# A change to a kernel

A Trainium2 kernel in raw Bass. Each change is traced through the code before it is run; then its result is given, and at the end why.

## The inputs

From the reference program:

~~~python
kernel_name = 'mk_xattn_seq_d2_seqx_r4_44d6f7'
~~~

The reference program's inputs, by name, type and shape:

~~~text
x: float32 [2, 512, 320]
ctx_768: float32 [2, 1024, 192]
L0_xattn_Wq: float32 [320, 320]
L0_xattn_Wk: float32 [192, 320]
L0_xattn_Wv: float32 [192, 320]
L0_xattn_Wq_ca: float32 [4, 320]
L0_xattn_Wk_ca: float32 [192, 320]
L0_xattn_Wv_ca: float32 [192, 320]
L0_xattn_Wout: float32 [320, 320]
L0_xattn_b_out: float32 [320]
L1_xattn_n1_g: float32 [320]
L1_xattn_n1_b: float32 [320]
L1_xattn_q1: float32 [320, 320]
L1_xattn_k1: float32 [320, 320]
L1_xattn_v1: float32 [320, 320]
L1_xattn_o1_w: float32 [320, 320]
L1_xattn_o1_b: float32 [320]
L1_xattn_n2_g: float32 [320]
L1_xattn_n2_b: float32 [320]
L1_xattn_q2: float32 [320, 320]
L1_xattn_k2: float32 [192, 320]
L1_xattn_v2: float32 [192, 320]
L1_xattn_o2_w: float32 [320, 320]
L1_xattn_o2_b: float32 [320]
L1_xattn_n3_g: float32 [320]
L1_xattn_n3_b: float32 [320]
L1_xattn_ff_w1: float32 [320, 2560]
L1_xattn_ff_b1: float32 [2560]
L1_xattn_ff_w2: float32 [1280, 320]
L1_xattn_ff_b2: float32 [320]
~~~

## The kernel

This version passes the check below. Parts that the changes do not touch are left out, as marked.

~~~python
import numpy as np
import concourse.bass as bass
from concourse import mybir
F32 = mybir.dt.float32
F32R = mybir.dt.float32r
ALU = mybir.AluOpType
ACT = mybir.ActivationFunctionType
AX = mybir.AxisListType
B, SQ, D = 2, 512, 320
SK, DC = 1024, 192
TOK = B * SQ
TT = TOK // 128
FTILES = [(0, 128), (128, 128), (256, 64)]
KF = len(FTILES)
CT, CP = 2, 96
NCA = 4
UQ = DC
H0, D0 = 8, 40
H1, D1 = 20, 16
FF = 4 * D
FT = FF // 128
EPS = 1e-5
RING = 4
PRING = 4
SLOTS = 4
SBANKS = (4, 5, 6)
W0, W1 = D0 + 2, D1 + 1
V0, V1 = H0 * W0 + 64 - W0, H1 * W1 + 32 - W1
OBANK = 7
# ... lines 30 to 51 left out
    def base(self, j):
        return 64 * (j % self.stack)
    def column(self, j, q):
        return (j % self.stack * self.inner + j // self.stack) * self.nqt + q
A_MAIN = Attention("main", H0, D0, 64, 1, SQ, 128, SK - NCA, 13)
A_CA = Attention("ca", H0, D0, 64, 1, UQ, 96, SQ, 10)
A_SELF = Attention("self", H1, D1, 32, 2, SQ, 128, SQ, 8)
A_CROSS = Attention("cross", H1, D1, 32, 2, SQ, 128, SK, 12)
class Group:
    def __init__(self, a, n, number):
        self.a, self.n, self.number = a, n, number
        self.turn = number % SLOTS
# ... lines 64 to 85 left out
    def pairs_to(self, i):
        return self.first_pair[i] + self.groups[i].a.kt * self.groups[i].a.pairs
    def chunks_at(self, s):
        reach = [s0 + self.groups[i].a.lead for s0, (i, t) in enumerate(self.steps[:s + 1])]
        before = max([self.lead - 1] + reach[:-1])
        return range(before + 1, max(before, reach[-1]) + 1)
    def chunk(self, c):
        if c < len(self.steps):
            i, t = self.steps[c]
            a = self.groups[i].a
            ended = i - 1 if t == 0 and i > 0 else None
            return ended, [(i, m) for m in range(t * a.per_step, (t + 1) * a.per_step)]
        return (len(self.groups) - 1 if c == len(self.steps) else None), []
S_FIRST = Stream("first", (A_MAIN, A_CA), 0)
S_SELF = Stream("self", (A_SELF,), 16)
S_CROSS = Stream("cross", (A_CROSS,), 26)
def build(nc, ins, out_dram):
    at = [16512]
    def place(name, shape, dt=F32, offset=None):
        size = int(np.prod(shape[1:])) * 4
        if offset is None:
            offset = at[0]
            at[0] += -(-size // 32) * 32
        return nc.alloc_sbuf_tensor_at(name, shape, dt, offset=offset)
    def region(size):
        start = at[0]
        at[0] += size
        return start
# ... lines 114 to 181 left out
    PS = nc.alloc_psum_tensor("PS", [128, 8, 512], F32)
    def dram(name, shape):
        return nc.dram_tensor(name, shape, F32, kind="Internal").ap()
# ... lines 185 to 189 left out
    def sem(name):
        count[0] += 1
        return nc.alloc_semaphore(name)
# ... lines 193 to 202 left out
    ALL_A, ALL_C, ALL_B = 16 * len(loads["a"]), 16 * len(loads["c"]), 16 * (len(loads["b"]) + 1)
    def rows_of(dst, b, m, c, n):
        f0, fn = FTILES[m]
        return dst[:, b * D + f0:b * D + f0 + fn, c:c + n].rearrange("t f n -> f t n")
    def feat_job(w, parts, ktiles, src, m, b, c, n, dst):
        f0, fn = FTILES[m]
        return dict(kind="s", mm=[(w[0:p, k, f0:f0 + fn], src(k, p)) for k, p in zip(range(ktiles), parts)],
                    m=fn, n=n, src=None, dst=rows_of(dst, b, m, c, n))
    XP = [128, 128, 64]
    CPS = [CP, CP]
    def x_cols(b):
        return lambda k, p: act_t[0:p, k, b * SQ:(b + 1) * SQ]
    def c_cols(b, c):
        return lambda k, p: ctx_t[0:p, k, b * SK + c:b * SK + c + 512]
    def v_job(mm, layer, dst, tile):
        return dict(kind="v", mm=mm, layer=layer, src=None, dst=dst[:, tile, :])
    C_FROM = 2 * B * KF
# ... lines 220 to 234 left out
    def second_jobs():
        jobs = []
        for b in range(B):
            for c in (0, 512):
                jobs += [feat_job(w_k2, CPS, CT, c_cols(b, c), m, b, c, 512, k2_d) for m in range(KF)]
            for t in range(8):
                jobs.append(v_job([(ctx_t[0:CP, k, b * SK + t * 128:b * SK + t * 128 + 128], w_v2[0:CP, k, :])
                                   for k in range(CT)], 1, v2c, b * 8 + t))
        return jobs
    def self_jobs():
        jobs = []
        for b in range(B):
            for m in range(KF):
                jobs.append(feat_job(w_s0, XP, KF, x_cols(b), m, b, 0, SQ, q1_d))
                jobs.append(feat_job(w_s1, XP, KF, x_cols(b), m, b, 0, SQ, k1_d))
        return jobs
    def self_value_jobs():
        jobs = []
        for b in range(B):
            for t in range(4):
                jobs.append(v_job([(act_t[0:p, k, (b * 4 + t) * 128:(b * 4 + t + 1) * 128], w_s2[0:p, k, :])
                                   for k, p in enumerate(XP)], 1, v1c, b * 4 + t))
        return jobs
    def cross_jobs():
        return [feat_job(w_s0, XP, KF, x_cols(b), m, b, 0, SQ, q2_d) for b in range(B) for m in range(KF)]
    class Projection:
        def __init__(self, name, jobs, banks=(0, 1, 2, 3), vbanks=(4, 5)):
# ... lines 262 to 278 left out
            self.padded = sem(name + "_padded") if nv else None
            if not ns:
                return
            self.high = sem(name + "_high")
            self.low = sem(name + "_low")
            self.stored = [sem(f"{name}_stored{s}") for s in range(RING)]
        def wait_stored(self, eng):
            for s in range(RING):
                n = len(range(s, self.ns, RING))
                if n:
                    eng.wait_ge(self.stored[s], 16 * n)
# ... lines 290 to 294 left out
    def share(ph, x, of):
        n = len(ph.jobs)
        return ph.jobs[x * n // of:(x + 1) * n // of]
    def split_bank(ph, j):
        return PS[0:j["m"], ph.banks[j["i"] % len(ph.banks)], 0:j["n"]]
    def value_bank(ph, j):
        return PS[:, ph.vbanks[j["i"] % 2], 0:D]
    def inputs_in(eng, ph, j):
        if ph is first and j["at"] == C_FROM:
            eng.wait_ge(loaded_c, ALL_C)
    def pe_projection(pe, ph, jobs=None):
        nb = len(ph.banks)
        for j in ph.jobs if jobs is None else jobs:
            inputs_in(pe, ph, j)
            if not j["mm"]:
                continue
            if j["kind"] == "s":
# ... lines 312 to 321 left out
    def heads_of(v, heads, w):
        return v[:, 0:heads * w].rearrange("p (h w) -> p h w", w=w)
# ... lines 324 to 343 left out
    def dve_projection(dve, ph, jobs=None):
        for j in ph.jobs if jobs is None else jobs:
            if j["kind"] == "s":
                i = j["i"]
                dve.wait_ge(ph.high, i + 1)
                nc.vector.tensor_tensor(split[0:j["m"], i % RING, 1, 0:j["n"]],
                                        split_bank(ph, j) if j["mm"] else j["src"],
                                        split[0:j["m"], i % RING, 0, 0:j["n"]].bitcast(F32),
                                        ALU.subtract).then_inc(ph.low, 1)
    def sp_projection(sp, ph, jobs=None):
        for j in ph.jobs if jobs is None else jobs:
            i = j["i"]
            if j["kind"] == "s":
                sp.wait_ge(ph.low, i + 1)
                sp.dma_start(j["dst"], split[0:j["m"], i % RING, :, 0:j["n"]].bitcast(F32)).then_inc(
                    ph.stored[i % RING], 16)
# ... lines 360 to 376 left out
    m_loaded = [sem(f"m_loaded{s}") for s in range(SLOTS)]
    first_ones, stack_ones, v1_set = sem("first_ones"), sem("stack_ones"), sem("v1_set")
    brought, m_brought = [0] * (2 * SLOTS), [0] * SLOTS
    for st in (S_FIRST, S_SELF, S_CROSS):
        for g in st.groups:
            if g.a is A_CA:
                g.place = g.n
                g.q_t = q_sl[g.n // 2][:, 512 * (g.n % 2):512 * (g.n % 2) + 512]
                g.k_t = k_sl[g.n // 2][:, 1024 * (g.n % 2):1024 * (g.n % 2) + 1024]
            else:
                s = g.number % SLOTS
                g.place = 2 * s
                g.q_t, g.k_t = q_sl[s][:, :], k_sl[s][:, :]
            brought[g.place] += 16 * 4 * g.a.stack
            m_brought[g.turn] += 16 * 2 * g.a.stack
            g.loads, g.m_loads = brought[g.place], m_brought[g.turn]
    def q_view(g):
        a = g.a
        return g.q_t[:, 0:a.inner * a.nq].rearrange("p (i n) -> p i n", i=a.inner)
    def k_view(g):
        a = g.a
        return g.k_t[:, 0:a.inner * a.row].rearrange("p (i n) -> p i n", i=a.inner)
    def sp_load_q(sp, g):
        a = g.a
        for e in range(a.stack):
            r0 = (g.n * a.stack + e) * a.d * a.inner
            both = a.qd[:, r0:r0 + a.d * a.inner, :].rearrange("s (d i) n -> s d (i n)", i=a.inner)
            f, w = a.base(e), a.inner * a.nq
            sp.dma_start(g.q_t[f:f + 2 * a.d, 0:w].bitcast(F32),
                         both[0].unsqueeze(1).to_broadcast([a.d, 2, w])).then_inc(q_loaded[g.place], 16)
            sp.dma_start(g.q_t[f + 2 * a.d:f + 3 * a.d, 0:w].bitcast(F32), both[1]).then_inc(q_loaded[g.place], 16)
    def sp_load_k(sp, g):
        a = g.a
        for e in range(a.stack):
            r0 = (g.n * a.stack + e) * a.d * a.inner
            both = a.kd[:, r0:r0 + a.d * a.inner, :].rearrange("s (d i) n -> s d (i n)", i=a.inner)
            f, w = a.base(e), a.inner * a.row
            sp.dma_start(g.k_t[f:f + 2 * a.d, 0:w].bitcast(F32),
                         both.rearrange("s d n -> d s n")).then_inc(q_loaded[g.place], 16)
            sp.dma_start(g.k_t[f + 2 * a.d:f + 3 * a.d, 0:w].bitcast(F32), both[0]).then_inc(q_loaded[g.place], 16)
    def sp_load_m(sp, st, i):
        g = st.groups[i]
        a = g.a
        sp.wait_ge(st.score_free, 3 + st.flip_use[i] + 1)
        cols = a.cols // a.stack
        for e in range(a.stack):
            for part in range(2):
                f = a.base(e) + a.rows + part
                sp.dma_start(g.q_t[f:f + 1, 0:cols * a.qt].bitcast(F32).rearrange("o (c n) -> o c n", n=a.qt),
                             msplit[e * cols:(e + 1) * cols, g.turn, part, 0:a.qt].bitcast(F32)).then_inc(
                    m_loaded[g.turn], 16)
    def sp_load(sp, st, i):
        sp_load_k(sp, st.groups[i])
        sp_load_q(sp, st.groups[i])
    def sp_first(sp):
        st = S_FIRST
        first.wait_stored(sp)
        sp.wait_ge(first_ones, 1)
        for i in range(SLOTS):
            sp_load(sp, st, i)
        for x in range(A_MAIN.kt + 1):
            sp_projection(sp, second, share(second, x, st.lead))
        sp_load_m(sp, st, 0)
        for x in range(A_MAIN.kt + 1, st.lead):
            sp_projection(sp, second, share(second, x, st.lead))
        nm = A_MAIN.groups
        for i in range(nm):
            sp_load_m(sp, st, i + 1)
            if i == nm - 1:
                sp_load_m(sp, st, nm + 1)
            sp.wait_ge(st.pair, st.pairs_to(i))
            if i + SLOTS < nm:
                sp_load(sp, st, i + SLOTS)
            else:
                c = nm + 2 * (i + SLOTS - nm)
                sp_load(sp, st, c)
                sp_load(sp, st, c + 1)
        for i in range(nm + 2, len(st.groups)):
            sp_load_m(sp, st, i)
    def sp_self(sp):
        st = S_SELF
        selfp.wait_stored(sp)
        sp.wait_ge(stack_ones, 1)
        for i in range(SLOTS - 1):
            sp_load(sp, st, i)
        sp_load_m(sp, st, 0)
        sp_load(sp, st, SLOTS - 1)
        for i in range(len(st.groups) - 1):
            sp_load_m(sp, st, i + 1)
            if i + SLOTS < len(st.groups):
                sp.wait_ge(st.pair, st.pairs_to(i))
                sp_load(sp, st, i + SLOTS)
    def sp_cross(sp):
        st, before = S_CROSS, S_SELF
        second.wait_stored(sp)
        for i in range(SLOTS):
            sp.wait_ge(before.pair, before.pairs_to(len(before.groups) - SLOTS + i))
            sp_load_k(sp, st.groups[i])
        sp_projection(sp, crossp)
        crossp.wait_stored(sp)
        for i in range(SLOTS):
            sp_load_q(sp, st.groups[i])
        sp_load_m(sp, st, 0)
        for i in range(len(st.groups) - 1):
            sp_load_m(sp, st, i + 1)
            if i + SLOTS < len(st.groups):
                sp.wait_ge(st.pair, st.pairs_to(i))
                sp_load(sp, st, i + SLOTS)
    def pe_attention(pe, st, side=None):
        pe.sem_inc(st.used, PRING)
        def item(i, m):
            g = st.groups[i]
            a = g.a
            j, q, c = a.items[m]
            k = st.item_use[i, m]
            if m == 0:
                pe.wait_ge(q_loaded[g.place], g.loads)
            pe.wait_ge(st.score_free, k + 1)
            c0, cn = a.chunks[c]
            f = a.base(j)
            nc.tensor.matmul(PS[0:a.qt, SBANKS[k % 3], 0:cn],
                             q_view(g)[f:f + a.rows, j // a.stack, q * a.qt:(q + 1) * a.qt],
                             k_view(g)[f:f + a.rows, j // a.stack, c0:c0 + cn],
                             start=True, stop=True).then_inc(st.score, 1)
        def flip(i):
            g = st.groups[i]
            a = g.a
            k = st.flip_use[i]
            pe.wait_ge(st.neg_ready, i + 1)
            pe.wait_ge(st.score_free, k + 1)
            nc.tensor.transpose(PS[0:a.cols, SBANKS[k % 3], 0:a.qt], negm[0:a.qt, g.turn, 0:a.cols],
                                ident[0:a.qt, 0:a.qt]).then_inc(st.score, 1)
        def maxima(chunks, part=0, of=1):
            for c in chunks:
                ended, items = st.chunk(c)
                for i, m in items[part * len(items) // of:(part + 1) * len(items) // of]:
                    item(i, m)
                if ended is not None and part == of - 1:
                    flip(ended)
        def scores(i, t, p):
            g = st.groups[i]
            a = g.a
            sz = a.size[t]
            if t == 0 and p == 0:
                pe.wait_ge(m_loaded[g.turn], g.m_loads)
            x = st.first_pair[i] + t * a.pairs + p
            pe.wait_ge(st.exp, x + 1)
            for half in range(2):
                j = 2 * p + half
                f = a.base(j)
                mm = nc.tensor.matmul(PS[0:sz, 2 * (x % 2) + half, 0:a.nq],
                                      k_view(g)[f:f + a.rows + 2, j // a.stack, t * 128:t * 128 + sz],
                                      q_view(g)[f:f + a.rows + 2, j // a.stack, :], start=True, stop=True)
            mm.then_inc(st.pair, 1)
        def values(i, t, p):
            g = st.groups[i]
            a = g.a
            sz, w = a.size[t], a.width
            if t == 0 and p == 0:
                pe.wait_ge(st.out_read, i + 1)
                if a is A_CA and g.n == 0:
                    pe.wait_ge(x_filled, TT)
            x = st.first_pair[i] + t * a.pairs + p
            pe.wait_ge(st.exp, x + 3)
            per = a.groups // B
            tile = g.n // per * (a.row // 128) + t
            for half in range(2):
                j = 2 * p + half
                h = g.n % per * a.g + j
                mm = nc.tensor.matmul(PS[w * j:w * j + w, OBANK, 0:a.nq],
                                      a.vc[0:sz, tile, a.vw * h:a.vw * h + w],
                                      probs[0:sz, x % PRING, half, 0:a.nq],
                                      start=(t == 0), stop=(t == a.kt - 1), tile_position=(0, w * j))
            mm.then_inc(st.used, 1)
        for x in range(st.lead):
            maxima([x])
            if side is not None:
                pe_projection(pe, side, share(side, x, st.lead))
        if side is not None:
            if side.ns:
                pe.wait_ge(side.low, side.ns)
            pe.wait_ge(side.padded, side.nv)
        one = st.groups[0].a.pairs == 1
        for s in range(2 if one else 1):
            for p in range(st.groups[0].a.pairs):
                scores(*st.steps[s], p)
        if one:
            for s in range(0, len(st.steps), 2):
                for u in (s, s + 1):
                    if u + 2 < len(st.steps):
                        scores(*st.steps[u + 2], 0)
                    maxima(st.chunks_at(u))
                values(*st.steps[s], 0)
                values(*st.steps[s + 1], 0)
        else:
            for s in range(len(st.steps)):
                for p in range(2):
                    if s + 1 < len(st.steps):
                        scores(*st.steps[s + 1], p)
                    maxima(st.chunks_at(s), p, 2)
                for p in range(2):
                    values(*st.steps[s], p)
    def act_attention(act, st):
        act.sem_inc(st.exp, 2)
        x = 0
        for i, t in st.steps:
            a = st.groups[i].a
            for p in range(a.pairs):
                act.wait_ge(st.pair, x + 1)
                act.wait_ge(st.used, x + 1)
                nc.scalar.activation(probs[0:a.size[t], x % PRING, :, 0:a.nq],
                                     PS[0:a.size[t], 2 * (x % 2):2 * (x % 2) + 2, 0:a.nq],
                                     ACT.Exp, scale=a.scale).then_inc(st.exp, 1)
                x += 1
    def dve_attention(dve, st, side=None):
        dve.sem_inc(st.score_free, 3)
        dve.sem_inc(st.out_read, 1)
        def negate(i):
            g = st.groups[i]
            a = g.a
            nch = len(a.chunks)
            dve.wait_ge(st.score_free, 3 + st.item_use[i, len(a.items) - 1] + 1)
            nc.vector.tensor_reduce(negm[0:a.qt, g.turn, 0:a.cols],
                                    maxp[0:a.qt, g.turn, 0:a.cols * nch].rearrange("p (c k) -> p c k", k=nch),
                                    AX.X, ALU.max, negate=True).then_inc(st.neg_ready, 1)
        def reduce(i, m):
            g = st.groups[i]
            a = g.a
            j, q, c = a.items[m]
            k = st.item_use[i, m]
            dve.wait_ge(st.score, k + 1)
            o = a.column(j, q) * len(a.chunks) + c
            nc.vector.tensor_reduce(maxp[0:a.qt, g.turn, o:o + 1], PS[0:a.qt, SBANKS[k % 3], 0:a.chunks[c][1]],
                                    AX.X, ALU.max).then_inc(st.score_free, 1)
        def halve(i):
            g = st.groups[i]
            a = g.a
            k = st.flip_use[i]
            dve.wait_ge(st.score, k + 1)
            src = PS[0:a.cols, SBANKS[k % 3], 0:a.qt]
            nc.vector.tensor_copy(msplit[0:a.cols, g.turn, 0, 0:a.qt], src).then_inc(st.m_high, 1)
            dve.wait_ge(st.m_high, i + 1)
            nc.vector.tensor_tensor(msplit[0:a.cols, g.turn, 1, 0:a.qt], src,
                                    msplit[0:a.cols, g.turn, 0, 0:a.qt].bitcast(F32),
                                    ALU.subtract).then_inc(st.score_free, 1)
        def maxima(chunks, normalising=None):
            for c in chunks:
                ended, items = st.chunk(c)
                if ended is not None:
                    negate(ended)
                for n, (i, m) in enumerate(items):
                    if n == 1 and normalising is not None:
                        normalise(*normalising)
                        normalising = None
                    reduce(i, m)
                if ended is not None:
                    halve(ended)
            if normalising is not None:
                normalise(*normalising)
        def normalise(i, part):
            g = st.groups[i]
            a = g.a
            n = a.nq // 32
            view = turned[:, 0:a.nq].rearrange("p (b r) -> p b r", r=32)
            if part == 0:
                dve.wait_ge(st.used, PRING + st.pairs_to(i))
                if i > 0:
                    before = st.groups[i - 1]
                    dve.wait_ge(before.a.out_done, before.n + 1)
                nc.vector.transpose(turned[:, 0:a.nq], PS[:, OBANK, 0:a.nq]).then_inc(st.out_read, 1)
            elif part == 1:
                dve.wait_ge(st.out_read, i + 2)
                nc.vector.reciprocal(recip[:, 0:n], view[:, :, 0]).then_inc(st.norm, 1)
            elif part == 2:
                dve.wait_ge(st.norm, 2 * i + 1)
                nc.vector.tensor_tensor(view, view, recip[:, 0:n].rearrange("p (b o) -> p b o", o=1)
                                        .to_broadcast([128, n, 32]), ALU.mult).then_inc(st.norm, 1)
            elif part == 3:
                dve.wait_ge(st.norm, 2 * i + 2)
                nc.vector.transpose(a.dest[:, g.n, 0:a.nq], turned[:, 0:a.nq]).then_inc(a.out_done, 1)
        for x in range(st.lead):
            maxima([x])
            if side is not None:
                dve_projection(dve, side, share(side, x, st.lead))
        for s, (i, t) in enumerate(st.steps):
            maxima(st.chunks_at(s), normalising=(i - 1, t) if t < 4 and i > 0 else None)
        for part in range(4):
            normalise(len(st.groups) - 1, part)
    x_blank, x_filled = sem("x_blank"), sem("x_filled")
    def pool_blank(v, heads, w, ones):
        nc.gpsimd.memset(v[:, :, heads * w:], 0.0)
        for c in ones:
            o = nc.gpsimd.memset(v[:, :, 0:heads * w].rearrange("p t (h w) -> p t h w", w=w)[:, :, :, c:c + 1], 1.0)
        return o
    def pool_x_values(pool):
        pool.wait_ge(first.low, first.ns)
        pool_blank(vxc, H0, W0, (0, 32)).then_inc(x_blank, 1)
        pool.wait_ge(x_blank, 1)
        pool.wait_ge(loaded_x, 16)
        for t in range(TT):
            v, o = resid[:, t, :].rearrange("p (h d) -> p h d", d=D0), heads_of(vxc[:, t, :], H0, W0)
            nc.gpsimd.tensor_copy(o[:, :, 1:32], v[:, :, 0:31])
            nc.gpsimd.tensor_copy(o[:, :, 33:42], v[:, :, 31:40]).then_inc(x_filled, 1)
        pool.wait_ge(x_filled, TT)
    def pool_rows_first(pool):
        for s in range(SLOTS):
            m = nc.gpsimd.memset(k_sl[s][96:128, :].bitcast(F32), 1.0)
        m.then_inc(first_ones, 1)
        pool.wait_ge(first_ones, 1)
    def pool_rows_stacked(pool):
        st = S_FIRST
        pool.wait_ge(st.used, PRING + st.all_pairs)
        pool_blank(v1c, H1, W1, (0,)).then_inc(v1_set, 1)
        pool.wait_ge(v1_set, 1)
        for s in range(SLOTS):
            for f in (32, 96):
                m = nc.gpsimd.memset(k_sl[s][f:f + 32, :].bitcast(F32), 1.0)
        m.then_inc(stack_ones, 1)
        pool.wait_ge(stack_ones, 1)
    ca_prod, ca_evac = sem("ca_prod"), sem("ca_evac")
    ca_chain = sem("ca_chain")
    ca_ready = sem("ca_ready")
    def pe_ca_weights(pe):
        pe.wait_ge(first.low, first.ns)
        for b in range(B):
            for i, w in enumerate((w_kca, w_vca)):
                for m, (f0, fn) in enumerate(FTILES):
                    for k in range(CT):
                        c0 = b * SK + SK - NCA
                        mm = nc.tensor.matmul(PS[0:fn, 2 * b + i, 4 * m:4 * m + 4], w[0:CP, k, f0:f0 + fn],
                                              ctx_t[0:CP, k, c0:c0 + NCA], start=(k == 0), stop=(k == CT - 1))
                mm.then_inc(ca_prod, 1)
        pe.wait_ge(ca_evac, 4)
        for b in range(B):
            for m, (f0, fn) in enumerate(FTILES):
                mm = nc.tensor.matmul(PS[0:32, 2 * b, 0:D], vbd[0:fn, b, m, :, :].rearrange("p h t -> p (h t)"),
                                      w_s1[0:fn, m, :], start=(m == 0), stop=(m == KF - 1))
            mm.then_inc(ca_prod, 1)
    def dve_ca_weights(dve):
        for b in range(B):
            for i, dst in enumerate((kbd, vbd)):
                dve.wait_ge(ca_prod, 2 * b + i + 1)
                for m, (f0, fn) in enumerate(FTILES):
                    o = nc.vector.tensor_tensor(dst[0:fn, b, m, :, :],
                                                hmask[0:fn, m, :].rearrange("p (h t) -> p h t", t=NCA),
                                                PS[0:fn, 2 * b + i, 4 * m:4 * m + 4].rearrange(
                                                    "p (o t) -> p o t", o=1).to_broadcast([fn, H0, NCA]), ALU.mult)
                o.then_inc(ca_evac, 1)
        for b in range(B):
            dve.wait_ge(ca_prod, 4 + b + 1)
            nc.vector.tensor_copy(vw[:, b, :], PS[0:32, 2 * b, 0:D]).then_inc(ca_evac, 1)
    def pe_ca_tail(pe):
        for b in range(B):
            pe.wait_ge(A_CA.out_done, A_CA.groups)
            if b:
                pe.wait_ge(ca_ready, 5 * b)
            for m, (f0, fn) in enumerate(FTILES):
                for g in range(4):
                    mm = nc.tensor.matmul(PS[0:fn, m, 0:UQ], w_pad_b[:, g, f0:f0 + fn], ca_t[:, b * 4 + g, :],
                                          start=(g == 0), stop=(g == 3))
                mm.then_inc(ca_prod, 1)
            pe.wait_ge(ca_ready, 5 * b + 3)
            for h in range(2):
                for m, (f0, fn) in enumerate(FTILES):
                    mm = nc.tensor.matmul(PS[0:CP, 3, 32 * h:32 * h + 32], q2t[0:fn, m, 96 * h:96 * h + 96],
                                          kbd[0:fn, b, m, :, :].rearrange("p h t -> p (h t)"),
                                          start=(m == 0), stop=(m == KF - 1))
            mm.then_inc(ca_prod, 1)
            pe.wait_ge(ca_evac, 6 + 2 * b + 2)
            for h in range(2):
                mm = nc.tensor.matmul(PS[0:32, 4, 0:SQ], p3[:, b, h, :], onehot[:, h, :],
                                      start=(h == 0), stop=(h == 1))
            mm.then_inc(ca_prod, 1)
    def act_ca_tail(act):
        for b in range(B):
            for m, (f0, fn) in enumerate(FTILES):
                act.wait_ge(ca_prod, 6 + 5 * b + m + 1)
                nc.scalar.copy(q2t[0:fn, m, :], PS[0:fn, m, 0:UQ]).then_inc(ca_ready, 1)
            act.wait_ge(ca_evac, 6 + 2 * b + 1)
            nc.scalar.activation(p3[:, b, :, :], s3[:, :, :], ACT.Exp, scale=A_CA.scale).then_inc(ca_ready, 1)
            act.wait_ge(ca_prod, 6 + 5 * b + 5)
            nc.scalar.copy(ep3[:, b, :], PS[0:32, 4, 0:SQ]).then_inc(ca_ready, 1)
    def dve_ca_tail(dve):
        for b in range(B):
            dve.wait_ge(ca_prod, 6 + 5 * b + 4)
            view = "p h (g t) -> p (h g) t"
            s_in = PS[0:CP, 3, 0:64].rearrange("p (g t) -> p g t", t=NCA)
            m16 = recip[0:CP, 0:16]
            nc.vector.tensor_reduce(m16, s_in, AX.X, ALU.max).then_inc(ca_chain, 1)
            dve.wait_ge(ca_chain, 3 * b + 1)
            nc.vector.tensor_tensor(s3[:, :, :].rearrange(view, t=NCA), s_in,
                                    m16.rearrange("p (g o) -> p g o", o=1).to_broadcast([CP, 16, NCA]),
                                    ALU.subtract).then_inc(ca_evac, 1)
            dve.wait_ge(ca_ready, 5 * b + 4)
            e = p3[:, b, :, :].rearrange(view, t=NCA)
            nc.vector.tensor_reduce(recip[0:CP, 16:32], e, AX.X, ALU.add).then_inc(ca_chain, 1)
            dve.wait_ge(ca_chain, 3 * b + 2)
            nc.vector.reciprocal(recip[0:CP, 0:16], recip[0:CP, 16:32]).then_inc(ca_chain, 1)
            dve.wait_ge(ca_chain, 3 * b + 3)
            nc.vector.tensor_tensor(e, e, recip[0:CP, 0:16].rearrange("p (g o) -> p g o", o=1)
                                    .to_broadcast([CP, 16, NCA]), ALU.mult).then_inc(ca_evac, 1)
    class Join:
        def __init__(self, groups, w, bias, norm, ca):
            self.groups, self.w, self.bias, self.norm, self.ca = groups, w, bias, norm, ca
            self.doubled = norm == 2
            self.ftiles = [(0, 128), (128, 128), (256, 128)] if self.doubled else FTILES
            self.base = norm * TT
            self.end = self.base + TT
        biased = sem("join_biased")
        product = sem("join_product")
        added = sem("join_added")
        chain = sem("join_chain")
        root = sem("join_root")
        normed = sem("join_normed")
        flipped = sem("join_flipped")
        ready = sem("join_ready")
    join0 = Join(4, w_pad_a, 0, 0, True)
    join1 = Join(5, w_pad_b, 1, 1, False)
    join2 = Join(5, w_pad_a, 2, 2, False)
    def pool_bias(pool, jn):
        for t in range(TT):
            o = nc.gpsimd.tensor_tensor(resid[:, t, :], resid[:, t, :], brows[:, jn.bias, :], ALU.add)
        o.then_inc(jn.biased, 1)
    def pe_join(pe, jn, a):
        pe.wait_ge(a.out_done, a.groups)
        if jn.ca:
            pe.wait_ge(ca_ready, 10)
        def product(t):
            b, c = t // 4, (t % 4) * 128
            if t >= 4:
                pe.wait_ge(jn.added, jn.base + t - 3)
            for g in range(jn.groups):
                mm = nc.tensor.matmul(PS[:, t % 4, 0:D], out_t[:, b * jn.groups + g, c:c + 128], jn.w[:, g, :],
                                      start=(g == 0), stop=(g == jn.groups - 1 and not jn.ca))
            if jn.ca:
                mm = nc.tensor.matmul(PS[:, t % 4, 0:D], ep3[:, b, c:c + 128], vw[:, b, :], start=False, stop=True)
            mm.then_inc(jn.product, 1)
        def flip(t):
            pe.wait_ge(jn.normed, jn.base + t + 1)
            if t >= 4:
                pe.wait_ge(jn.ready, jn.base + t - 3)
            for m, (f0, fn) in enumerate(jn.ftiles):
                mm = nc.tensor.transpose(PS[0:fn, 4 + t % 4, 128 * m:128 * m + 128], xhat[:, t % 2, f0:f0 + fn],
                                         ident[:, :])
            mm.then_inc(jn.flipped, 1)
        for t in range(TT + 2):
            if t < TT:
                product(t)
            if t >= 2:
                flip(t - 2)
    def dve_join(dve, jn):
        dve.wait_ge(jn.biased, jn.norm + 1)
        for t in range(TT):
            dve.wait_ge(jn.product, jn.base + t + 1)
            nc.vector.tensor_tensor(resid[:, t, :], PS[:, t % 4, 0:D], resid[:, t, :], ALU.add).then_inc(jn.added, 1)
            dve.wait_ge(jn.added, jn.base + t + 1)
# ... lines 833 to 847 left out
        def flipped(t):
            act.wait_ge(jn.flipped, jn.base + t + 1)
            for m, (f0, fn) in enumerate(jn.ftiles):
                c = 6 * jn.norm + m
                o = nc.scalar.activation(act_t[0:fn, m, t * 128:(t + 1) * 128],
                                         PS[0:fn, 4 + t % 4, 128 * m:128 * m + 128], ACT.Identity,
                                         bias=params[0:fn, c + 3:c + 4], scale=params[0:fn, c:c + 1])
            o.then_inc(jn.ready, 1)
# ... lines 856 to 865 left out
    def w1_part(w, m):
        return w[:, :, :].rearrange("p k (v f) -> p k v f", v=2)[:, :, :, m * 128:(m + 1) * 128]
    def ff_parts(kind, x):
        if kind == "act":
            return [w[:, 0:2, x * SQ:(x + 1) * SQ] for w in (act_t, act_high, act_low)]
        if kind == "rest":
            return [act_t[64:128, 2, x * SQ:(x + 1) * SQ], act_high[64:128, 2, x * SQ:(x + 1) * SQ],
                    act_high[64:128, 2, x * SQ:(x + 1) * SQ]]
        if kind == "w1":
            return [w1_part(w, x) for w in (w1_raw, w1_high, w1_low)]
        if kind == "w2":
            return [w[:, x, :] for w in (w2_raw, w2_high, w2_low)]
        return [w[:, x % FT, :] for w in (ff_raw, ff_high, ff_low)]
    def after_inner(i):
        parts = []
        if i < FT:
            parts += [("w1", i + 2)] if i + 2 < FT else []
            parts += [("w2", i)]
        if i == 4:
            parts += [("act", 1), ("rest", 1)]
        return parts
    BEFORE = [("act", 0), ("rest", 0), ("w1", 0), ("w1", 1)]
    FF_SPLITS = BEFORE + [p for i in range(B * FT) for p in after_inner(i) + [("inner", i)]]
    def is_split(kind, x):
        return FF_SPLITS.index((kind, x)) + 1
# ... lines 891 to 903 left out
    def dve_split(dve, kind, x):
        raw, high, low = ff_parts(kind, x)
        dve.wait_ge(split_high, is_split(kind, x))
        nc.vector.tensor_tensor(low, raw, high.bitcast(F32), ALU.subtract).then_inc(split_low, 1)
    UP_TERMS = [(w, k, a) for k in range(2)
# ... lines 909 to 926 left out
        def down(t):
            if t % 4 == 0:
                pe.wait_ge(split_low, is_split("inner", FT * (t // 4 + 1) - 1))
            if t >= 4:
                pe.wait_ge(ff_out, t - 3)
            rows = slice((t % 4) * 128, (t % 4 + 1) * 128)
            for m in range(FT):
                for n, (a, w) in enumerate(((ff_high, w2_high), (ff_high, w2_low), (ff_low, w2_high))):
                    mm = nc.tensor.matmul(PS[:, 4 + t % 4, 0:D], a[:, m, rows], w[:, m, :],
                                          start=(m == 0 and n == 0), stop=(m == FT - 1 and n == 2))
            mm.then_inc(ff_down, 1)
# ... lines 938 to 959 left out
        def result(t):
            dve.wait_ge(ff_down, t + 1)
            nc.vector.tensor_tensor(resid[:, t, :], PS[:, 4 + t % 4, 0:D], resid[:, t, :], ALU.add).then_inc(ff_out, 1)
# ... lines 963 to 1098 left out
def kernel(**inputs):
# ... lines 1100 to 1104 left out
    def tiles(a, p=128):
        n = -(-a.shape[0] // p)
        full = _np.zeros((n * p, a.shape[1]), a.dtype)
        full[:a.shape[0]] = a
        return full.reshape(n, p, a.shape[1]).transpose(1, 0, 2)
    def doubled(t):
        t = _np.array(t)
        t[64:128, 2] = t[0:64, 2]
        return t
    def by_group(w, heads, d, width):
        g = 128 // width
        full = _np.zeros((heads // g, 128, w.shape[1]), w.dtype)
        for h in range(heads):
            r = width * (h % g)
            full[h // g, r + 1:r + 1 + min(d, 31)] = w[h * d:h * d + min(d, 31)]
            if d > 31:
                full[h // g, r + 33:r + 33 + d - 31] = w[h * d + 31:(h + 1) * d]
        if heads // g < 5:
            full = _np.concatenate([full, _np.zeros((5 - heads // g, 128, w.shape[1]), w.dtype)])
        return full.transpose(1, 0, 2)
    def order(a):
        return _np.array([(n * a.g + a.stack * j + e) * a.d + f for n in range(a.heads // a.g)
                          for e in range(a.stack) for f in range(a.d) for j in range(a.inner)])
# ... lines 1128 to 1157 left out
    for name, a in feed.items():
        a = _np.ascontiguousarray(a)
        arrays[f"in_{name}"] = a
        args[name] = nc.dram_tensor(f"in_{name}", a.shape, _mybir.dt.from_np(a.dtype), kind="ExternalInput").ap()
    out = nc.dram_tensor("out_0", (TOK, D), _mybir.dt.float32, kind="ExternalOutput").ap()
# ... lines 1163 to 1166 left out
~~~

## The check

Each version is built for the chip and then run in the instruction-level simulator with its race detector on. The run must end, and the outputs must be finite and agree with the reference within bounds. A version can fail by a data race, a semaphore race, a deadlock, NaN or inf, wrong values, a read of memory that it has not written, or a refusal by the build. The simulator fills memory that was never written with NaN and refuses most reads of bytes that still belong to an earlier tile.

## Change 1, to the kernel above

~~~diff
--- before.py
+++ after.py
@@ -574,7 +574,6 @@
                     if s + 1 < len(st.steps):
                         scores(*st.steps[s + 1], p)
                     maxima(st.chunks_at(s), p, 2)
-                for p in range(2):
                     values(*st.steps[s], p)
     def act_attention(act, st):
         act.sem_inc(st.exp, 2)
~~~

### Trace

1. The diff has one hunk, in the `else` branch of `pe_attention`. The second `for p in range(2):` goes, so `values(*st.steps[s], p)` now follows `maxima(st.chunks_at(s), p, 2)` inside the first p loop. It touches PE issue order only: score banks 0-3, SBANKS 4-6, OBANK 7, and `st.exp`, `st.pair`, `st.used`, `st.out_read`, `st.score`, `st.score_free`, `st.neg_ready`. No operand or count changes.

2. Which streams run it? `one = st.groups[0].a.pairs == 1` selects the other branch for S_FIRST. Self and cross have width 32, so `w * j` for j=0..3 fills 128 partitions, giving 2 pairs and 4 heads per group. There are 20·2/4 = 10 groups, which agrees with the stream numbers 16 and 26. Self has kt = 512/128 = 4 (40 steps) and cross has kt = 8 (80 steps). `Attention.__init__` is partly left out; the last arguments, 8 and 12, are taken as the `lead` used by `chunks_at`.

3. Does the order break the score or probs rings? Old order at s=0: scores 2, scores 3, values 0, values 1. New order: scores 2, values 0, scores 3, values 1. `scores` for pair x waits `st.exp` ≥ x+1. ACT pre-increments by 2, so this means exp of pair x-2 is complete, and banks 2·(x%2) and the next are free. `values` waits x+3, so exp of x is complete. ACT waits `st.used` ≥ x+1 with 4 pre-incremented, so values x-4 are complete. All of these count by pair and keep pair order. `values(0)` needs exp 0, which scores 2 has already waited for, so this question closes with no race.

4. OBANK: `values` at t=0, p=0 waits `st.out_read` ≥ i+1. Group i may overwrite bank 7 only after `normalise(i-1, 0)` has read it. That protection still stands, but the wait now sits ahead of the second half of `maxima`. Can the DVE reach `normalise(i-1, 0)` without that second half?

5. Ordinary group start, self s=4 (group 1, t=0). `chunks_at(4)` is range(12, 13), the step of group 3, t=0, with `ended` = 2. Items per group: 4 heads × 4 query tiles × 1 chunk = 16, four per step. PE issues part 0 (items 0 and 1), then waits `out_read` ≥ 2. DVE runs `negate(2)`, `reduce` of item 0, then at `n == 1` runs `normalise(0, 0)`. Its wait on `used` for group 0 was met at s=3. `out_read` becomes 2 and PE goes on to items 2, 3 and the flip. Item 0 lies in part 0, so this start closes.

6. End of the chunks in self: chunk 40 = len(steps). `chunk(40)` returns `(9, [])`: `ended` = 9 and no items. It is taken at s = 40 - 8 = 32, and `steps[32]` is group 8, t=0. The DVE call there has `normalising=(7, 0)`, since t < 4 and i > 0.

7. DVE at s=32: `negate(9)` runs, its reduces having been issued through chunk 39. The items loop is empty, so the `n == 1` branch never fires. Next is `if ended is not None: halve(ended)`, with `dve.wait_ge(st.score, k + 1)` for the flip of group 9. Only after it comes the trailing `if normalising is not None: normalise(*normalising)`.

8. PE at s=32, new order: `scores(*st.steps[33], 0)` passes. `maxima([40], 0, 2)` issues no item, and `part == of - 1` is false, so no flip. Then `values(8, 0, 0)` waits `out_read` ≥ 9. Increments so far are 1 initial plus normalise part 0 for groups 0..6, giving 8. The ninth comes from `normalise(7, 0)`, which stands behind `halve(9)` in the DVE stream. `halve(9)` needs the transpose from `flip(9)`, which PE issues only in part 1, behind this `values`.

9. Does anything else supply either count? `st.score` is incremented by PE items and flips only, and `st.out_read` only by the pre-increment and normalise part 0. The waits are in each engine's own program order, so the cycle is closed: PE waits for DVE's `out_read`, DVE waits for PE's `score`. In the old order both `maxima` parts, flip included, came before `values`, so `halve(9)` and then `normalise(7, 0)` could run.

10. Cross: chunk 80 falls at s = 80 - 12 = 68, group 8, t=4. There `t < 4` is false and `normalising` is None, and `values` at t=4 does not wait on `out_read`. Cross has no such cycle there, but it comes after self in the data flow.

11. Weighing: the rings and bank 7 stay ordered, so no race or wrong value comes first. The self stream's step 32 is a circular wait on every schedule, resting on lead 8 and kt 4. The forecast is a hang in self attention.

Verdict before the run: it deadlocks (chance of passing: 4 in 100).

### Result

The version deadlocked.

~~~text
DeadlockException: Deadlock detected!
simulate(): machine quiescent with 19 timeline(s) still parked — deadlock:
  core 0 I-2909: parked on SemWait { wait: SyncWait { sync_type: semaphore, id: 156, ant_name: Some("self_out_read"), wait_mode: sem_ge_imm, wait_value: Some(9), wait_reg: None }, receive_overhead_ns: 12 }
  core 0 I-518: parked on SemWait { wait: SyncWait { sync_type: semaphore, id: 150, ant_name: Some("self_score_free"), wait_mode: sem_ge_imm, wait_value: Some(173), wait_reg: None }, receive_overhead_ns: 0 }
  core 0 I-6258: parked on SemWait { wait: SyncWait { sync_type: semaphore, id: 153, ant_name: Some("self_pair"), wait_mode: sem_ge_imm, wait_value: Some(68), wait_reg: None }, receive_overhead_ns: 4 }
  core 0 I-8280: parked on SemWait { wait: SyncWait { sync_type: semaphore, id: 149, ant_name: Some("self_score"), wait_mode: sem_ge_imm, wait_value: Some(170), wait_reg: None }, receive_overhead_ns: 7 }
  core 0 I-9525: parked on SemWait { wait: SyncWait { sync_type: semaphore, id: 193, ant_name: Some("join_normed"), wait_mode: sem_ge_imm, wait_value: Some(16), wait_reg: None }, receive_overhead_ns: 35 }
[cut]
~~~

## Trying a fix

Steps 6 to 9 found it. `self_out_read` at 9 is PE's `values(8, 0, 0)`; `self_score` at 170 is DVE's `halve(9)`, whose flip has k = 169. `normalise` has to precede `halve` when chunk 40 has no items; that keeps the interleaved `values`.

~~~diff
--- before.py
+++ after.py
@@ -629,4 +629,7 @@
                         normalising = None
                     reduce(i, m)
+                if normalising is not None:
+                    normalise(*normalising)
+                    normalising = None
                 if ended is not None:
                     halve(ended)
~~~

At s=32 `normalise(7, 0)` needs `used` at 68, which `values` through step 31 supplies. It raises `out_read` to 9, so PE reaches `flip(9)` and `halve(9)` follows. In the first stream only a later normalise part, likely part 2, moves before the last `halve`, and it waits on DVE work alone. Cross keeps its order at step 68. Counts and buffers stay the same. A remaining wait in left-out code is the small risk. Chance of passing: 94 in 100.

The patched version passed the check.

The run confirms that the build and every stream end with right values; the patched version was not run on a chip. It cures the fault and keeps `values` interleaved. It gives up only DVE order: on a chunk that ends a group and has fewer than two items, so that `n == 1` is never reached, `halve` now follows the pending `normalise` part. Another place is PE's `maxima`, which could issue the flip in part 0 when `items` is empty. The try was too narrow on the first stream: by the printed arguments a chunk of an `A_CA` group has one item (4 items over 4 steps), so the added block also acts before earlier `halve` calls, with part 3 at chunks 64 and 72 and part 2 at chunks 80, 84, 88, 92 and 96. Those parts wait only on DVE work, so the order change adds no cycle. This count rests on step and chunk tables that are partly left out.

## Why change 1 failed

The rule comes from the code: a wait may not stand in its engine's program order before the increment that its partner needs to reach the increment waited for. The original order was protected because both `maxima` halves, flip included, preceded `values`. A chip would hang too (not run); the Trainium skill's page on debugging hangs lists unsatisfiable semaphore waits as a cause.

The trace in hindsight. The forecast was right, by the true cause. Steps 6 to 8 decided it, and they hold.

Step 2 inferred `lead` and the pair count from printed arguments and uses, since `Attention.__init__` is partly left out. The wait values in the message settle that doubt for self. The patched version supports step 3, that the rings stay ordered, in the simulator only. It does not test step 10, because its added block would break such a cycle in cross as well; step 10 rests on the recount. The trace named no second fault, and the run showed none.

To carry over. When an engine's wait is moved ahead of work that another engine consumes, trace the steps where the item list is empty or too short to reach the release while end-of-group work remains. A release placed inside the item loop may then fall behind a wait on that moved work.
